# A change to a kernel

A Trainium2 kernel in raw Bass. Each change is traced through the code before it is run; then its result is given, and at the end why.

## The inputs

From the reference program:

~~~python
kernel_name = 'mk_gnn_preln_d4_gnn_r64_4281f3'
~~~

The reference program's inputs, by name, type and shape:

~~~text
x: float32 [100000, 64]
src: int32 [50000]
dst: int32 [50000]
edge_attr_16: float32 [50000, 16]
edge_type_4: int32 [50000]
edge_weight1: float32 [50000, 1]
node_type_2: int32 [100000]
L0_gnn_w1_l: float32 [64, 128]
L0_gnn_w1_r: float32 [64, 128]
L0_gnn_w1_e: float32 [1, 128]
L0_gnn_att1: float32 [8, 16]
L0_gnn_b1: float32 [128]
L0_gnn_w2_l: float32 [128, 128]
L0_gnn_w2_r: float32 [128, 128]
L0_gnn_w2_e: float32 [1, 128]
L0_gnn_att2: float32 [2, 64]
L0_gnn_b2: float32 [64]
L0_gnn_wc: float32 [64, 64]
L0_gnn_bc: float32 [64]
L0_gnn_ln_g: float32 [64]
L0_gnn_ln_b: float32 [64]
L0_gnn_wr: float32 [64, 64]
L0_gnn_br: float32 [64]
L0_gnn_lnr_g: float32 [64]
L0_gnn_lnr_b: float32 [64]
L1_gnn_W: float32 [64, 64]
L1_gnn_a: float32 [1, 128]
L2_gnn_weight: float32 [8, 64, 64]
L2_gnn_w_comp: float32 [16, 8]
L2_gnn_bias: float32 [1, 64]
L3_gnn_W_l: float32 [64, 64]
L3_gnn_b_l: float32 [64]
L3_gnn_W_r: float32 [64, 64]
L3_gnn_b_r: float32 [64]
L3_gnn_W_e: float32 [16, 64]
L3_gnn_att: float32 [4, 16]
L3_gnn_bias: float32 [64]
L3_gnn_gamma: float32 [64]
L3_gnn_beta: float32 [64]
~~~

## The kernel

This version passes the check below. Parts that the changes do not touch are left out, as marked.

~~~python
from contextlib import ExitStack
import concourse.bass as bass
from concourse import mybir
ALU = mybir.AluOpType
ACT = mybir.ActivationFunctionType
F32 = mybir.dt.float32
I32 = mybir.dt.int32
BF16 = mybir.dt.bfloat16
X = mybir.AxisListType.X
P = 128
N, D = 100000, 64
E = 50000
CH = 512
J = CH // P
NCH = -(-E // CH)
EP = NCH * CH
EF = EP // P
U = 2
# ... lines 19 to 28 left out
class Chain:
    def __init__(self, eng, sem, per_step):
        self.eng, self.sem, self.per = eng, sem, per_step
    def at(self, it):
        self.base, self.n = it * self.per, 0
    def __call__(self, ins):
        self.n += 1
        ins.then_inc(self.sem, 1)
        self.eng.wait_ge(self.sem, self.base + self.n)
    def done(self):
        assert self.n == self.per, (self.n, self.per)
def steps(eng, body, last=NIT):
    body(0, True)
    with eng.Fori(1, last) as it:
        body(it, False)
def hold(eng, turn, *waits):
    for sem, value in waits:
        eng.wait_ge(sem, value)
        eng.sem_inc(turn, 1)
def rows(dram, n):
# ... lines 49 to 54 stand in the diff
    return dram[bass.ds(n * CH, CH)].unsqueeze(0).partition_broadcast(parts)
def flow(eng, stages, total=NCH, slots=2):
    stages = [(s[0], s[1], total if len(s) < 3 else s[2]) for s in stages]
    lag = max(s for s, _, _ in stages)
    first = -(-(lag + slots) // slots) * slots
    last = total // slots * slots
    def step(t):
        for s, fn, chunks in stages:
            n = t - s
            if 0 <= n < chunks:
                fn(n, n % slots, n // slots, n >= slots)
    for t in range(first):
        step(t)
    with eng.Fori(first // slots, last // slots) as i:
        for u in range(slots):
            for s, fn, _ in stages:
                n = i * slots + (u - s)
                fn(n, (u - s) % slots, i + (u - s) // slots, True)
    for t in range(last, total + lag):
        step(t)
def later(n, least=1):
    return not isinstance(n, int) or n >= least
def chunks_of(k, slots, total=NCH):
    return len(range(k, total, slots))
def bcast(ap, n):
    return ap.unsqueeze(2).to_broadcast([ap.shape[0], ap.shape[1], n])
class Mem:
# ... lines 82 to 89 left out
    def sb(self, name, shape, dt=F32):
        return self.ctx.enter_context(self.nc.sbuf_tensor(f"{self.tag}_{name}", shape, dt))
    def ps(self, name, shape, dt=F32):
        return self.ctx.enter_context(self.nc.psum_tensor(f"{self.tag}_{name}", shape, dt))
    def sem(self, name):
        self.semaphores.append(self.nc.alloc_semaphore(f"{self.tag}_{name}"))
        return self.semaphores[-1]
    def sems(self, name, n=U):
        return [self.sem(f"{name}{i}") for i in range(n)]
def setup_block(nc, a, T, C):
    with ExitStack() as ctx:
# ... lines 101 to 109 left out
        fn = m.sb("fn", [P, EF])
        st = m.sb("st", [P, EF])
# ... lines 112 to 181 left out
        def _(sp):
# ... lines 183 to 207 left out
            for dram, sbt in ((T["SRC"], srci), (T["DST"], dstg), (T["SCAT"], scat), (T["POS"], pos), (T["START"], st),
                              (T["KEEP"], keep), (T["ENDM"], en), (T["ET"], etf)):
                sp.dma_start(full(dram), sbt[:, :]).then_inc(stores, 16)
# ... lines 211 to 218 left out
            sp.dma_start(T["EA"][16:18, :].rearrange("a (b c) -> a b c", c=CH * 7),
                         ones[:, :].unsqueeze(1).to_broadcast([2, NCH // 7, CH * 7])).then_inc(stores, 16)
# ... lines 221 to 225 left out
            sp.dma_start(T["SSRC"][0:1].unsqueeze(0), minus[:, :]).then_inc(stores, 16)
# ... lines 227 to 229 left out
        def _(act):
            act.wait_ge(pads, 1)
            n = 0
            def load(dst, src):
                act.dma_start(dst, src).then_inc(wl, 16)
                return 1
# ... lines 236 to 251 left out
            for name, key in (("lng", "L0_gnn_ln_g"), ("lnb", "L0_gnn_ln_b"), ("lrg", "L0_gnn_lnr_g"), ("lrb", "L0_gnn_lnr_b"),
                              ("gamma", "L3_gnn_gamma"), ("beta", "L3_gnn_beta"), ("bias3", "L3_gnn_bias")):
                n += load(C[name][:, :], a[key].unsqueeze(0).partition_broadcast(P))
            n += load(C["bias2"][:, :], a["L2_gnn_bias"].partition_broadcast(P))
            for name, w, b in (("wca", "L0_gnn_wc", "L0_gnn_bc"), ("wra", "L0_gnn_wr", "L0_gnn_br")):
                n += load(C[name][0:D, :], a[w])
                n += load(C[name][D:D + 1, :], a[b].unsqueeze(0))
# ... lines 259 to 265 stand in the diff
                    n += load(C["cstk"][32 * r + 8 * q:32 * r + 8 * q + 8, 16 * q:16 * q + 16], comp)
            for name, key, H, W in (("att1b", "L0_gnn_att1", 8, 16), ("att2b", "L0_gnn_att2", 2, 64), ("att3b", "L3_gnn_att", 4, 16)):
                for h in range(H):
                    n += load(C[name][h * W:(h + 1) * W, h:h + 1], a[key][h].unsqueeze(1))
            act.wait_ge(wl, 16 * n)
PART_OPS = 5
def three_parts(nc, ch, x, parts, rest):
# ... lines 273 to 278 left out
def index_block(nc, a, T, C):
    with ExitStack() as ctx:
# ... lines 281 to 283 left out
        s_in, s_sc = m.sems("in"), m.sems("sc")
        lpt, ntt, tab = (m.sb(x, [P, NTAB], I32) for x in ("lpt", "ntt", "tab"))
        s_nt, s_tl, s_tc, s_tab, s_clr = (m.sem(x) for x in "nt tl tc tab clr".split())
        NTF = N // NTAB
        turn = m.sem("turn")
# ... lines 289 to 298 left out
        s_sort, s_seed, s_cl, s_ld, s_tq, s_tp, s_tr, sorted_, s_so = (
            m.sem(x) for x in "sort seed cl ld tq tp tr sorted so".split())
# ... lines 301 to 303 left out
        def _(sp):
            def positions(it, first):
                for k in range(U):
                    if not first:
                        sp.wait_ge(s_sc[k], 16 * J * it)
                    sp.dma_start(si[k][:, :], words(T["SCAT"], it * U + k)).then_inc(s_in[k], 16)
                    sp.dma_start(pv[k][:, :], words(T["POS"], it * U + k)).then_inc(s_in[k], 16)
            sp.wait_ge(s_clr, 1)
            sp.dma_start(ntt[0:NTF, :], a["node_type_2"][0:NTF * NTAB].rearrange("(p f) -> p f", f=NTAB)).then_inc(s_nt, 16)
            sp.dma_start(ntt[NTF:NTF + 1, 0:N - NTF * NTAB], a["node_type_2"][NTF * NTAB:N].unsqueeze(0)).then_inc(s_nt, 16)
# ... lines 314 to 405 left out
                        last = nc.tensor.transpose(bank[:, b * P:(b + 1) * P], tile_[:, b * P:(b + 1) * P], C["ident"][:, :])
                last.then_inc(s_tp, 1)
        @block.scalar
        def _(act):
            act.wait_ge(s_cl, 1)
            act.dma_start(srcs[0:full, :], a["src"][0:full * SF].rearrange("(p f) -> p f", f=SF)).then_inc(s_ld, 16)
            act.dma_start(srcs[full:full + 1, 0:E - full * SF], a["src"][full * SF:E].unsqueeze(0)).then_inc(s_ld, 16)
            for n, cur in enumerate(current_at_turns()):
                act.wait_ge(s_tp, n + 1)
                nc.scalar.activation(key[cur][:, :], bk[:, :], ACT.Copy)
                nc.scalar.activation(pay[cur][:, :], bp[:, :], ACT.Copy).then_inc(s_tr, 1)
def positions_block(nc, T):
    with ExitStack() as ctx:
        m = Mem(nc, ctx, "po")
        full = lambda t: t.rearrange("(p f) -> p f", f=EF)
# ... lines 421 to 427 stand in the diff
        def _(sp):
# ... lines 429 to 449 stand in the diff
def row_moments(nc, x, bn):
    for g in range(x.shape[1]):
        last = nc.vector.bn_stats(bn[:, g, :], x[:, g, :])
    return last
def norm_factors(nc, ch, bn, sm, ready):
    v = nc.vector
    me, ve, mo, vo = (bn[:, :, i] for i in (1, 2, 4, 5))
    mean2, t1, t2, var, y = (sm[:, i, :] for i in range(5))
    v.tensor_tensor(mean2, me, mo, ALU.add)
    v.tensor_tensor(t2, ve, vo, ALU.add)
    ch(v.tensor_tensor(t1, me, mo, ALU.subtract))
    ch(v.tensor_tensor(var, t1, t1, ALU.mult))
    ch(v.scalar_tensor_tensor(t1, var, 16.0, t2, ALU.mult, ALU.add))
    ch(v.tensor_scalar(var, t1, 1.0 / D, EPS, ALU.mult, ALU.add))
    ch(v.tensor_scalar(t1.bitcast(I32), var.bitcast(I32), 1, None, ALU.logical_shift_right))
    ch(v.tensor_scalar(y.bitcast(I32), t1.bitcast(I32), -1.0, RSQRT_SEED, ALU.mult, ALU.add))
    for _ in range(3):
        ch(v.tensor_tensor(t1, y, y, ALU.mult))
        ch(v.scalar_tensor_tensor(t2, t1, -0.5, var, ALU.mult, ALU.mult))
        ch(v.scalar_tensor_tensor(y, t2, 1.5, y, ALU.add, ALU.mult))
    v.scalar_tensor_tensor(sm[:, 5, :], mean2, -0.5, y, ALU.mult, ALU.mult).then_inc(ready, 1)
def gat_block(nc, a, T, C, tag, H, R, wide):
    with ExitStack() as ctx:
        m = Mem(nc, ctx, tag)
        W = P if wide else D
        SL = 4
        L = 2 if wide else 3
        slots = range(SL)
        NE = 18 if tag == "g" else 9
        ix = [m.sb(f"ix{k}", [P, 2, J], I32) for k in slots]
# ... lines 480 to 482 left out
        hT = [m.sb(f"hT{k}", [P, CH]) for k in slots]
# ... lines 484 to 497 left out
        if not wide:
            bn = m.sb("bn", [P, J * 2, 6])
            sm = m.sb("sm", [P, 6, J * 2])
            hn = [m.sb(f"hn{k}", [P, J, 2, D]) for k in slots]
# ... lines 502 to 504 left out
        if tag == "g":
            xb = [m.sb(f"xb{k}", [P, J, 2, D]) for k in slots]
        bT, bZ, bX, bS, bF0, bF1, bF2, bO = (m.ps(f"bank{b}", [P, CH]) for b in range(8))
        s_ix, s_g, s_xb, s_ext, s_start, s_st, s_xst = (m.sems(x, SL) for x in "ix g xb ext start st xst".split())
# ... lines 509 to 511 left out
        split = lambda t: t.rearrange("r (p j) -> r p j", j=J)
# ... lines 513 to 672 left out
        def _(act):
# ... lines 674 to 695 left out
            def features(n, k, q, old):
# ... lines 697 to 701 left out
                else:
                    f(xl[k][:, :], bZ[D:P, :] if tag == "g" else bX[:, :], ACT.Identity,
                      bias=C["bl3" if tag == "g" else "b1"][:, 0:1]).then_inc(S["xl"], 1)
# ... lines 705 to 738 left out
        def _(pe):
            mm, tr = nc.tensor.matmul, nc.tensor.transpose
            wz, we, att, sel = ((C["wz1"], C["we1p"], C["att1b"], C["sel8"]) if tag == "a" else
                                (None, C["we2p"], C["att2b"], C["sel2"]) if tag == "b" else
                                (C["wz3"], C["we3"], C["att3b"], C["sel4"]))
            def turn(n, k, q, old):
# ... lines 745 to 758 left out
                last.then_inc(S["hT"], 1)
# ... lines 760 to 779 left out
            def factors(n, k, q, old):
# ... lines 781 to 784 left out
                mm(bF1[0:R, :], sel[:, :], ex[k][:, 1, :], start=True, stop=True).then_inc(S["b"], 1)
# ... lines 786 to 798 left out
            flow(pe, stages, slots=SL)
def weights_block(nc, T, C):
    with ExitStack() as ctx:
        m = Mem(nc, ctx, "we")
        ab = m.sb("ab", [D, 2, P])
        pi = m.sb("pi", [P, 1], I32)
        p5 = m.sb("p5", [P, 1], I32)
# ... lines 806 to 812 stand in the diff
        s_ch, s_parts = m.sem("ch"), m.sem("parts")
        block = ctx.enter_context(nc.Block())
        @block.sync
        def _(sp):
            sp.wait_ge(s_ch, 1 + PART_OPS)
            for l, name in enumerate(("we1p", "we2p")):
                for row in range(9):
                    sp.dma_start(C[name][row:row + 1, :], parts[row // 3][0:1, l * P:(l + 1) * P]).then_inc(s_parts, 16)
# ... lines 821 to 825 left out
        def _(dve):
            v = nc.vector
            ch = Chain(dve, s_ch, 1 + PART_OPS)
            ch.at(0)
            v.tensor_copy(wrow[:, 0:P], C["we1"][:, :])
            ch(v.tensor_copy(wrow[:, P:2 * P], C["we2"][:, :]))
            three_parts(nc, ch, wrow, parts, rest)
            for q in range(2):
                last = v.tensor_copy(ab[:, q, :], C["a1"][:, q:q + 1].to_broadcast([D, P]))
            last.then_inc(s_ab, 1)
# ... lines 836 to 842 stand in the diff
            v.tensor_copy(C["w1t"][:, :], pt[:, :])
            v.tensor_copy(C["wft"][:, :, :], pf[:, :, :]).then_inc(s_end, 1)
        @block.tensor
        def _(pe):
            pe.wait_ge(s_ab, 1)
# ... lines 848 to 855 stand in the diff
        m = Mem(nc, ctx, "m")
        SL = 4
        four, two = range(SL), range(2)
        hr = [m.sb(f"hr{k}", [P, J, D]) for k in four]
        h = [m.sb(f"h{k}", [D + 1, CH]) for k in four]
        g1T = [m.sb(f"g1T{k}", [D + 1, CH]) for k in four]
        bn = m.sb("bn", [P, 2 * J, 6])
        sm = m.sb("sm", [P, 6, 2 * J])
        xn = [[m.sb(f"xn{l}{k}", [P, J, D]) for k in four] for l in two]
        xs = [[m.sb(f"xs{l}{k}", [P, J, D]) for k in four] for l in two]
# ... lines 866 to 870 left out
        s_hr, s_st = m.sems("hr", SL), m.sems("st", SL)
        s_th, s_h = m.sem("th"), m.sem("h")
        s_mm, s_xn, s_sc, s_g, s_bn = ([m.sem(f"{x}{l}") for l in two] for x in "mm xn sc g bn".split())
        s_t, s_gT, s_d1, s_one, s_pturn, s_f, s_chn = (m.sem(x) for x in "t gT d1 one pturn f chn".split())
        s_chs = [m.sem(f"chs{l}") for l in two]
# ... lines 876 to 878 left out
        def _(sp):
            def load(n, k, q, old):
                if old:
                    sp.wait_ge(s_th, n - SL + 1)
                sp.dma_start(hr[k][:, :, :], rows(T["HR"], n)).then_inc(s_hr[k], 16)
            flow(sp, [(0, load)], slots=SL)
        @block.tensor
        def _(pe):
# ... lines 887 to 892 left out
                    last = nc.tensor.transpose(ph[k % 2][:, j * P:(j + 1) * P], hr[k][:, j, :], C["ident"][:, :])
                last.then_inc(s_th, 1)
            def first(n, k, q, old):
                pe.wait_ge(s_h, n + 1)
# ... lines 897 to 902 left out
            def turn(n, k, q, old):
# ... lines 904 to 907 left out
                    last = nc.tensor.transpose(pt[k % 2][:, j * P:(j + 1) * P], g[0][k][:, j, :], C["ident"][:, :])
# ... lines 909 to 919 left out
        def _(dve):
# ... lines 921 to 929 left out
            def moments(l):
                def fn(n, k, q, old):
                    dve.wait_ge(s_mm[l], n + 1)
                    row_moments(nc, pa[l][k % 2], bn[:, l * J:(l + 1) * J, :]).then_inc(s_bn[l], 1)
                    dve.wait_ge(s_bn[l], n + 1)
# ... lines 935 to 944 left out
            def scale(l):
                gb, bb = (C[x][:, :].unsqueeze(1).to_broadcast([P, J, D]) for x in gain[l])
                def fn(n, k, q, old):
                    gains[l].at(n)
                    dve.wait_ge(s_xn[l], n + 1)
                    if old:
                        dve.wait_ge(s_g[l], n - SL + 1)
                    gains[l](v.tensor_tensor(xs[l][k][:, :, :], xn[l][k][:, :, :], gb, ALU.mult))
                    v.tensor_tensor(xs[l][k][:, :, :], xs[l][k][:, :, :], bb, ALU.add).then_inc(s_sc[l], 1)
                    gains[l].done()
# ... lines 955 to 971 left out
                def fn(n, k, q, old):
                    act.wait_ge(s_f, n + 1 + 3 * l)
                    if old:
                        act.wait_ge(s_sc[l], n - SL + 1)
                    for j in range(J):
                        last = f(xn[l][k][:, j, :], pa[l][k % 2][:, j, :], ACT.Identity,
                                 bias=sm[:, 5, l * J + j:l * J + j + 1], scale=sm[:, 4, l * J + j:l * J + j + 1])
                    last.then_inc(s_xn[l], 1)
                return fn
            def gelu(l):
                def fn(n, k, q, old):
                    act.wait_ge(s_sc[l], n + 1)
                    if old:
                        act.wait_ge(s_d1, n - SL + 1)
                    f(g[l][k][:, :, :], xs[l][k][:, :, :], ACT.Gelu).then_inc(s_g[l], 1)
# ... lines 987 to 1002 left out
        two = range(2)
        ix = [m.sb(f"ix{k}", [P, 2, J], I32) for k in two]
        dg = [m.sb(f"dg{k}", [P, J, 2, D]) for k in two]
        xb = [m.sb(f"xb{k}", [P, J, 2, D]) for k in two]
        xs = [m.sb(f"xs{k}", [P, J, 2, D]) for k in two]
        hn = [m.sb(f"hn{k}", [P, J, 2 * D]) for k in two]
# ... lines 1009 to 1011 left out
        bn = m.sb("bn", [P, J * 2, 6])
        sm = m.sb("sm", [P, 6, J * 2])
        s_ix, s_g, s_ld, s_dd, s_hs, s_es = (m.sems(x, 2) for x in "ix g ld dd hs es".split())
        s_xs, s_f, s_hn, s_e, s_ch, s_che, s_turn = (m.sem(x) for x in "xs f hn e ch che turn".split())
# ... lines 1016 to 1019 left out
            def load(n, k, q, old):
                if old:
                    sp.wait_ge(s_g[k], NG * q)
                sp.dma_start(ix[k][:, 0, :], words(T["PSRC"], n)).then_inc(s_ix[k], 16)
                sp.dma_start(ix[k][:, 1, :], words(T["PDST"], n)).then_inc(s_ix[k], 16)
                if old:
                    sp.wait_ge(s_xs, n - 1)
                sp.dma_start(xb[k][:, :, :, :], rows(T["XSD"], n).rearrange("p j (s d) -> p j s d", s=2)
                             ).then_inc(s_ld[k], 16)
# ... lines 1029 to 1095 left out
        SL = 4
        ix = [m.sb(f"ix{k}", [P, J], I32) for k in range(SL)]
        val = [m.sb(f"val{k}", [P, J]) for k in range(SL)]
        s_ix, s_g, s_st = (m.sems(x, SL) for x in "ix g st".split())
        s_turn = m.sem("turn")
# ... lines 1101 to 1104 left out
            def load(n, k, q, old):
                if old:
                    sp.wait_ge(s_g[k], 16 * J * q)
                sp.dma_start(ix[k][:, :], words(T["EID"], n)).then_inc(s_ix[k], 16)
                if not gather:
                    sp.dma_start(val[k][:, :], words(T["SA"], n)).then_inc(s_ix[k], 16)
# ... lines 1111 to 1147 left out
        s_ld, s_st, s_ch, s_pe, s_up, s_ex, s_exd = (m.sem(x) for x in "ld st ch pe up ex exd".split())
# ... lines 1149 to 1162 left out
                    last = nc.tensor.transpose(prow[:, q, :], col[:, q:q + 1], C["ident"][:, :])
# ... lines 1164 to 1166 left out
                nc.tensor.transpose(pcol[:, :], carry[:, lo:lo + P], C["ident"][0:1, 0:1]).then_inc(s_pe, 1)
# ... lines 1168 to 1180 left out
            ch(v.tensor_scalar(B["last"][:, :], B["nlast"][:, :], -1.0, BIG, ALU.add, ALU.mult))
# ... lines 1182 to 1211 left out
def mix_block(nc, T, C):
    with ExitStack() as ctx:
        m = Mem(nc, ctx, "e")
        SL = 4
        four = range(SL)
        hs = [m.sb(f"hs{k}", [P, J, D]) for k in four]
        al = [m.sb(f"al{k}", [P, J]) for k in four]
        kp = [m.sb(f"kp{k}", [D, CH]) for k in four]
        dd = [m.sb(f"dd{k}", [P, J, D]) for k in four]
        mg = [m.sb(f"mg{k}", [P, J, D]) for k in four]
        ag = [m.sb(f"ag{k}", [D, CH]) for k in four]
# ... lines 1223 to 1228 left out
        s_ld, s_st = m.sems("ld", SL), m.sems("st", SL)
        s_mg, s_t, s_ag, s_w, s_ng, s_ex, s_o, s_ch, s_clear, s_pturn = (
            m.sem(x) for x in "mg t ag w ng ex o ch clear pturn".split())
        block = ctx.enter_context(nc.Block())
        split = lambda t: t.rearrange("r (p j) -> r p j", j=J)
        @block.sync
        def _(sp):
            def load(n, k, q, old):
                if old:
                    sp.wait_ge(s_o, n - SL + 1)
                for dst, src in ((hs[k][:, :, :], rows(T["HS"], n)), (al[k][:, :], words(T["AL"], n)),
                                 (kp[k][:, :], line(T["KEEP"], n, D)), (dd[k][:, :, :], rows(T["D1D"], n))):
                    sp.dma_start(dst, src).then_inc(s_ld[k], 16)
            flow(sp, [(0, load)], slots=SL)
        @block.vector
        def _(dve):
# ... lines 1245 to 1255 left out
            def sums(n, k, q, old):
# ... lines 1257 to 1261 left out
                v.tensor_tensor_scan(ag[k][:, :], kp[k][:, :], pt[k % 2][:, :], ag[(k - 1) % SL][:, CH - 1:CH],
                                     ALU.mult, ALU.add).then_inc(s_ag, 1)
# ... lines 1264 to 1266 left out
            def result(n, k, q, old):
# ... lines 1268 to 1270 left out
                if old:
                    dve.wait_ge(s_st[k], 16 * q)
                v.scalar_tensor_tensor(o[k][:, :, :], t[k][:, :, :], -1.0, dd[k][:, :, :], ALU.add, ALU.add
                                       ).then_inc(s_o, 1)
# ... lines 1275 to 1277 left out
        def _(pe):
            def turn(n, k, q, old):
# ... lines 1280 to 1283 left out
                    last = nc.tensor.transpose(split(pt[k % 2][:, :])[:, :, j], mg[k][:, j, :], C["ident"][:, :])
                last.then_inc(s_t, 1)
            def project(n, k, q, old):
                pe.wait_ge(s_ag, n + 1)
                if old:
                    pe.wait_ge(s_o, n - SL + 1)
                for j in range(J):
                    last = nc.tensor.matmul(pw[k][:, j, :], split(ag[k][:, :])[:, :, j], C["w1t"][:, :],
                                            start=True, stop=True)
# ... lines 1293 to 1295 left out
        def _(act):
# ... lines 1297 to 1299 left out
            def store(n, k, q, old):
                act.wait_ge(s_o, n + 1)
                act.dma_start(rows(T["D2"], n), o[k][:, :, :]).then_inc(s_st[k], 16)
            flow(act, [(4, store), (3, exponents)], slots=SL)
            for k in four:
                act.wait_ge(s_st[k], 16 * chunks_of(k, SL))
            act.dma_start(T["D2"][SENT:SENT + 1, :], T["D1"][SENT:SENT + 1, :]).then_inc(s_st[0], 16)
            act.wait_ge(s_st[0], 16 * chunks_of(0, SL) + 16)
# ... lines 1308 to 1477 stand in the diff
        m = Mem(nc, ctx, "fs")
        s_a, s_d = m.sem("a"), m.sem("d")
        block = ctx.enter_context(nc.Block())
        @block.vector
        def _(dve):
            nc.vector.tensor_tensor(C["c3row"][:, :], C["c3row"][:, :], C["bias2"][0:1, :], ALU.add).then_inc(s_a, 1)
        @block.sync
        def _(sp):
            sp.wait_ge(s_a, 1)
            sp.dma_start(T["D3"][SENT:SENT + 1, :], C["c3row"][:, :]).then_inc(s_d, 16)
            sp.wait_ge(s_d, 16)
            sp.dma_start(C["c3"][:, :], T["D3"][SENT].unsqueeze(0).partition_broadcast(P)).then_inc(s_d, 16)
            sp.wait_ge(s_d, 32)
def batch_block(nc, T, C):
    F = 56
    NC = EF // F
    with ExitStack() as ctx:
        m = Mem(nc, ctx, "bn")
        em = m.sb("em", [P, EF])
        ag = [m.sb(f"ag{i}", [P, F, D]) for i in range(2)]
        q = [m.sb(f"q{i}", [P, F, D]) for i in range(2)]
        sq = [m.sb(f"sq{i}", [P, F, D]) for i in range(2)]
        part = m.sb("part", [P, 2, NC, D])
        tot = m.sb("tot", [P, 2, D])
        t = m.sb("t", [P, 6, D])
        ps = m.ps("ps", [P, 2 * D])
        s_em, s_q, s_sq, s_r, s_ch, s_pe = (m.sem(x) for x in "em q sq r ch pe".split())
        s_ld = m.sems("ld", 2)
# ... lines 1506 to 1508 left out
        def _(sp):
            sp.dma_start(em[:, :], T["ENDM"].rearrange("(p f) -> p f", f=EF)).then_inc(s_em, 16)
            for c in range(NC):
                if c >= 2:
                    sp.wait_ge(s_q, c - 1)
                sp.dma_start(ag[c % 2][:, :, :], ag_v[:, c * F:(c + 1) * F, :]).then_inc(s_ld[c % 2], 16)
# ... lines 1515 to 1561 left out
            ch(v.tensor_tensor(C["k1"][:, :], y, C["gamma"][:, :], ALU.mult))
            ch(v.tensor_tensor(t1, mean, C["bias3"][:, :], ALU.add))
            ch(v.tensor_tensor(t2, C["bias3"][:, :], t1, ALU.subtract))
            ch(v.tensor_tensor(t1, t2, C["k1"][:, :], ALU.mult))
            ch(v.tensor_tensor(C["k0"][:, :], t1, C["beta"][:, :], ALU.add))
def nodes_block(nc, a, out, C):
    G = 20
    NR = P * G
    NF = N // NR
    PT = (N - NF * NR) // G
    SL = 3
    assert NF % SL == 0 and (NF * P + PT) * G == N
    with ExitStack() as ctx:
        m = Mem(nc, ctx, "n")
        x, x3, h, t, gl, y = ([m.sb(f"{name}{k}", [P, G, D]) for k in range(SL)] for name in "x x3 h t gl y".split())
        bn = m.sb("bn", [P, G, 6])
        sm = m.sb("sm", [P, 6, G])
        s_ld, s_st = m.sems("ld", SL), m.sems("st", SL)
        s_x3, s_f, s_h, s_t, s_gl, s_y, s_ch = (m.sem(q) for q in "x3 f h t gl y ch".split())
        block = ctx.enter_context(nc.Block())
        parts = lambda n: PT if isinstance(n, int) and n == NF else P
# ... lines 1583 to 1589 left out
            def load(n, k, q, old):
                if old:
                    sp.wait_ge(s_x3, n - SL + 1)
                sp.dma_start(x[k][0:parts(n), :, :], rows_of(a["x"], n)).then_inc(s_ld[k], 16)
# ... lines 1594 to 1601 left out
                nc.gpsimd.tensor_tensor(x3[k][0:np_, :, :], x[k][0:np_, :, :], bc("c3", np_), ALU.add).then_inc(s_x3, 1)
# ... lines 1603 to 1621 left out
                v.tensor_tensor(t[k][0:np_, :, :], h[k][0:np_, :, :], bc("k0", np_), ALU.add).then_inc(s_t, 1)
# ... lines 1623 to 1630 left out
        def _(act):
            f = nc.scalar.activation
            def normed(n, k, q, old):
# ... lines 1634 to 1637 left out
                for g in range(G):
                    last = f(h[k][0:np_, g, :], x3[k][0:np_, g, :], ACT.Relu,
                             bias=sm[0:np_, 5, g:g + 1], scale=sm[0:np_, 4, g:g + 1])
# ... lines 1641 to 1647 left out
            def store(n, k, q, old):
# ... lines 1649 to 1654 left out
def targets_block(nc, T, out, C):
    with ExitStack() as ctx:
        m = Mem(nc, ctx, "o")
        SL = 4
        four = range(SL)
        ix = [m.sb(f"ix{k}", [P, J], I32) for k in four]
        ag, h, x3, t1, t2, t3, gl, y = ([m.sb(f"{n}{k}", [P, J, D]) for k in four] for n in
                                        "ag h x3 t1 t2 t3 gl y".split())
        s_ld, s_sc = m.sems("ld", SL), m.sems("sc", SL)
        s_t, s_gl, s_y, s_ch, s_turn, s_spturn = (m.sem(q) for q in "t gl y ch turn spturn".split())
        block = ctx.enter_context(nc.Block())
        @block.sync
        def _(sp):
            def load(n, k, q, old):
                if old:
                    hold(sp, s_spturn, (s_y, n - SL + 1), (s_sc[k], 16 * J * q))
                for dst, src in ((ix[k][:, :], words(T["SCAT"], n)), (ag[k][:, :, :], rows(T["AG"], n)),
                                 (h[k][:, :, :], rows(T["HN3"], n)), (x3[k][:, :, :], rows(T["X3"], n))):
                    sp.dma_start(dst, src).then_inc(s_ld[k], 16)
            flow(sp, [(0, load)], slots=SL)
        @block.vector
        def _(dve):
            v = nc.vector
            ch = Chain(dve, s_ch, 2)
            k1, k0 = (C[w][:, :].unsqueeze(1).to_broadcast([P, J, D]) for w in ("k1", "k0"))
# ... lines 1680 to 1686 left out
            def result(n, k, q, old):
# ... lines 1688 to 1693 left out
        def _(act):
            def gelu(n, k, q, old):
                act.wait_ge(s_t, n + 1)
# ... lines 1697 to 1699 left out
        def _(pool):
# ... lines 1701 to 1707 left out
            for k in four:
                pool.wait_ge(s_sc[k], 16 * J * chunks_of(k, SL))
# ... lines 1710 to 1715 left out
def program(nc, a, out):
    T = {}
    def table(name, shape, dt=F32):
        T[name] = nc.dram_tensor(f"t_{name}", shape, dt, kind="Internal").ap()
# ... lines 1720 to 1726 left out
    table("EA", [18, EP])
    table("XSD", [EP, 2 * D])
    table("SSRC", [SORTED + 2])
    table("EID", [SORTED], I32)
    table("EL", [SORTED])
    table("AL", [SORTED])
    table("H1", [EP, P])
# ... lines 1734 to 1740 stand in the diff
        C = {name: m.sb(name, shape) for name, shape in (
            ("ident", [P, P]), ("sel8", [8, P]), ("sel2", [2, P]), ("sel4", [4, D]), ("att1b", [P, 8]),
            ("att2b", [P, 2]), ("att3b", [D, 4]), ("ones_row", [1, P]), ("wz1", [P, P]), ("we1", [1, P]),
            ("wl2", [P, P]), ("wr2", [P, P]), ("we2", [1, P]), ("wz3", [P, P]), ("we3", [18, P]), ("b1", [P, 1]),
            ("b2", [D, 1]),
# ... lines 1746 to 1753 stand in the diff
        weights_block(nc, T, C)
        index_block(nc, a, T, C)
        gat_block(nc, a, T, C, "a", 8, P, False)
        positions_block(nc, T)
        gat_block(nc, a, T, C, "b", 2, P, True)
        mlp_block(nc, T, C)
# ... lines 1760 to 1787 left out
~~~

## The check

Each version is built for the chip and then run in the instruction-level simulator with its race detector on. The run must end, and the outputs must be finite and agree with the reference within bounds. A version can fail by a data race, a semaphore race, a deadlock, NaN or inf, wrong values, a read of memory that it has not written, or a refusal by the build. The simulator fills memory that was never written with NaN and refuses most reads of bytes that still belong to an earlier tile. The race detector takes semaphore waits and drains, with what follows from them, as order. Queue order serves between TensorE's matmuls and transposes, except in the row-tile case below; on another engine it does not order a compute instruction's write after an earlier compute instruction's read, whatever the distance. It also counts as data races, when nothing orders them, two engines on one PSUM bank and 32-partition quadrant, reads included; two matmuls from different row tiles of one tiling mode into one bank and quadrant; and two Pool instructions in which different Q7 cores both read or both write the same 16 partitions, the cores being counted from each operand's start partition. A wait on an engine's compute instruction covers its earlier compute instructions. Most reads of SBUF or PSUM bytes last written under another tensor's name are refused, padding included.

## Change 1, to the kernel above

~~~diff
--- before.py
+++ after.py
@@ -49,6 +49,12 @@
     return dram[bass.ds(n * CH, CH), :].rearrange("(p j) d -> p j d", j=J)
 def words(dram, n):
     return dram[bass.ds(n * CH, CH)].rearrange("(p j) -> p j", j=J)
+def rows_of_two(dram, n):
+    return dram[bass.ds(n * 2 * CH, 2 * CH), :].rearrange("(u p j) d -> p u j d", u=2, j=J)
+def words_of_two(dram, n):
+    return dram[bass.ds(n * 2 * CH, 2 * CH)].rearrange("(u p j) -> p u j", u=2, j=J)
+def line_of_two(dram, n, parts):
+    return dram[bass.ds(n * 2 * CH, 2 * CH)].unsqueeze(0).partition_broadcast(parts)
 def cols(dram, n):
     return dram[:, bass.ds(n * CH, CH)]
 def line(dram, n, parts):
@@ -259,7 +265,9 @@
             n += load(C["w1"][:, :], a["L1_gnn_W"])
             for q in range(2):
                 n += load(C["a1"][:, q:q + 1], a["L1_gnn_a"][0, q * D:(q + 1) * D].unsqueeze(1))
-            n += load(C["wflat"][:, :, :], a["L2_gnn_weight"].rearrange("b i o -> (b i o)").rearrange("(q p i) -> p q i", p=P, i=D))
+            for q in range(4):
+                n += load(C["wflat"][:, q % 2, q // 2, :],
+                          a["L2_gnn_weight"].rearrange("b i o -> (b i o)").rearrange("(q p i) -> q p i", p=P, i=D)[q])
             comp = a["w_comp_t"]
             for r in range(4):
                 for q in range(4):
@@ -421,7 +429,7 @@
         raw = [m.sb(f"raw{i}", [P, EF], I32) for i in range(2)]
         at = [m.sb(f"at{i}", [P, EF], I32) for i in range(2)]
         kind = [m.sb(f"kind{i}", [P, EF], I32) for i in range(2)]
-        et, part, rel = (m.sb(x, [P, EF]) for x in ("et", "part", "rel"))
+        et, ks, rel = (m.sb(x, [P, EF]) for x in ("et", "ks", "rel"))
         s_ld, s_ch, s_done, s_st = (m.sem(x) for x in "ld ch done st".split())
         block = ctx.enter_context(nc.Block())
         @block.sync
@@ -429,21 +437,21 @@
             for t, name in ((raw[0], "VSRC"), (raw[1], "VDST"), (et, "ET")):
                 sp.dma_start(t[:, :], full(T[name])).then_inc(s_ld, 16)
             sp.wait_ge(s_done, 1)
-            for t, name in ((at[0], "PSRC"), (at[1], "PDST"), (rel, "REL")):
+            for t, name in ((at[0], "PSRC"), (at[1], "PDST"), (rel, "REL"), (ks, "KS")):
                 sp.dma_start(full(T[name]), t[:, :]).then_inc(s_st, 16)
-            sp.wait_ge(s_st, 48)
+            sp.wait_ge(s_st, 64)
         @block.vector
         def _(dve):
             v = nc.vector
-            ch = Chain(dve, s_ch, 2)
+            ch = Chain(dve, s_ch, 1)
             ch.at(0)
             dve.wait_ge(s_ld, 48)
             for i in range(2):
                 v.tensor_scalar(at[i][:, :], raw[i][:, :], 1, None, ALU.logical_shift_right)
                 last = v.tensor_scalar(kind[i][:, :], raw[i][:, :], 1, None, ALU.bitwise_and)
             ch(last)
-            ch(v.scalar_tensor_tensor(part[:, :], kind[0][:, :], 8.0, et[:, :], ALU.mult, ALU.add))
-            v.scalar_tensor_tensor(rel[:, :], kind[1][:, :], 4.0, part[:, :], ALU.mult, ALU.add).then_inc(s_done, 1)
+            v.tensor_copy(ks[:, :], kind[0][:, :])
+            v.scalar_tensor_tensor(rel[:, :], kind[1][:, :], 4.0, et[:, :], ALU.mult, ALU.add).then_inc(s_done, 1)
             ch.done()
 LN_OPS = 15
 RSQRT_SEED = float(0x5F3759DF)
@@ -806,7 +814,7 @@
         s_ab, s_iota, s_p5, s_pe, s_end = (m.sem(x) for x in "ab iota p5 pe end".split())
         pw = m.ps("pw", [P, P])
         pt = m.ps("pt", [D, D])
-        pf = m.ps("pf", [D, 4, P])
+        pf = m.ps("pf", [P, 2, P])
         wrow = m.sb("wrow", [1, 2 * P])
         parts = [m.sb(f"part{i}", [1, 2 * P], BF16) for i in range(3)]
         rest = [m.sb(f"rest{i}", [1, 2 * P]) for i in range(2)]
@@ -836,7 +844,7 @@
             dve.wait_ge(s_iota, 1)
             v.tensor_scalar(p5[:, :], pi[:, :], 5, None, ALU.logical_shift_right).then_inc(s_p5, 1)
             dve.wait_ge(s_p5, 1)
-            for q in range(4):
+            for q in range(2):
                 v.tensor_scalar(C["relp"][:, q:q + 1], p5[:, :], float(4 * q), None, ALU.add)
             dve.wait_ge(s_pe, 1)
             v.tensor_copy(C["wb"][:, :], pw[:, :])
@@ -848,8 +856,8 @@
             for q in range(2):
                 nc.tensor.matmul(pw[:, q * D:(q + 1) * D], ab[:, q, :], C["w1"][:, :], start=True, stop=True)
             nc.tensor.transpose(pt[:, :], C["w1"][:, :], C["ident"][0:D, 0:D])
-            for q in range(4):
-                last = nc.tensor.transpose(pf[:, q, :], C["wflat"][:, q, :], C["ident"][:, :])
+            for q in range(2):
+                last = nc.tensor.transpose(pf[:, q, :], C["wflat"][:, q, :, :].rearrange("p c i -> p (c i)"), C["ident"][:, :])
             last.then_inc(s_pe, 1)
 def mlp_block(nc, T, C):
     with ExitStack() as ctx:
@@ -1308,170 +1316,198 @@
 def relation_block(nc, T, C):
     with ExitStack() as ctx:
         m = Mem(nc, ctx, "f")
-        two = range(2)
-        ix = [m.sb(f"ix{k}", [P, J], I32) for k in two]
-        dg = [m.sb(f"dg{k}", [P, J, D]) for k in two]
-        xb = [m.sb(f"xb{k}", [P, J, D]) for k in two]
-        xs = [m.sb(f"xs{k}", [P, J, D]) for k in two]
-        hn = [m.sb(f"hn{k}", [P, J, D]) for k in two]
-        hT = [m.sb(f"hT{k}", [D, CH]) for k in two]
-        rl = [m.sb(f"rl{k}", [P, CH]) for k in two]
-        kp = [m.sb(f"kp{k}", [D, CH]) for k in two]
-        d2 = [m.sb(f"d2{k}", [P, J, D]) for k in two]
-        d2b = [m.sb(f"d2b{k}", [P, J, D]) for k in two]
-        sel = [[m.sb(f"sel{k}{g}", [P, CH]) for g in range(4)] for k in two]
-        ag = [m.sb(f"ag{k}", [D, CH]) for k in two]
-        o = [m.sb(f"o{k}", [P, J, D]) for k in two]
+        SL = 4
+        NB = NCH // 2
+        G = 2 * J
+        four, two = range(SL), range(2)
+        ix = [m.sb(f"ix{k}", [P, 2, J], I32) for k in four]
+        dg = [m.sb(f"dg{k}", [P, 2, J, D]) for k in four]
+        xb = [m.sb(f"xb{k}", [P, 2, J, D]) for k in four]
+        ks = [m.sb(f"ks{k}", [P, 2, J]) for k in four]
+        xs = [m.sb(f"xs{k}", [P, 2, J, D]) for k in two]
+        hn = [m.sb(f"hn{k}", [P, 2, J, 2, D]) for k in two]
+        hT = [m.sb(f"hT{k}", [P, 2, CH]) for k in two]
+        rl = [m.sb(f"rl{k}", [P, 2, CH]) for k in two]
+        kp = [m.sb(f"kp{k}", [D, 2, CH]) for k in two]
+        d2 = [m.sb(f"d2{k}", [P, 2, J, D]) for k in two]
+        d2b = m.sb("d2b", [P, 2, J, D])
+        sel = [[[m.sb(f"sel{k}{u}{g}", [P, CH]) for g in two] for u in two] for k in two]
+        ag = [m.sb(f"ag{k}", [D, 2, CH]) for k in two]
+        o = [m.sb(f"o{k}", [P, 2, J, D]) for k in two]
         srow = m.sb("srow", [1, D])
-        bn = m.sb("bn", [P, J, 6])
-        sm = m.sb("sm", [P, 6, J])
-        b_turn = m.ps("turn", [P, CH])
-        b_v = [m.ps(f"v{g}", [P, CH]) for g in range(4)]
-        b_m = [m.ps(f"m{k}", [P, CH]) for k in two]
-        b_back = m.ps("back", [P, CH])
-        s_ix, s_g, s_xb, s_rl, s_kp, s_d2, s_st = (m.sems(x, 2) for x in "ix g xb rl kp d2 st".split())
-        s_xs, s_f, s_hn, s_t, s_h, s_v, s_sel, s_m, s_ag, s_b, s_o, s_ch, s_cho, s_turn, s_end, s_pturn = (
-            m.sem(x) for x in "xs f hn t h v sel m ag b o ch cho turn end pturn".split())
+        bn = m.sb("bn", [P, G, 6])
+        sm = m.sb("sm", [P, 6, G])
+        by_kind = m.sb("bykind", [P, 2, 2, G])
+        b_turn = [m.ps(f"turn{u}", [P, CH]) for u in two]
+        b_v = [m.ps(f"v{g}", [P, CH]) for g in two]
+        b_m = [m.ps(f"m{u}", [P, CH]) for u in two]
+        b_back = [m.ps(f"back{k}", [P, 2, J, D]) for k in two]
+        s_ix, s_g, s_xb = (m.sems(x, SL) for x in "ix g xb".split())
+        s_rl, s_kp, s_d2, s_st = (m.sems(x, 2) for x in "rl kp d2 st".split())
+        s_xs, s_n, s_f, s_hn, s_t, s_h, s_v, s_sel, s_m, s_ag, s_b, s_o, s_ch, s_cho, s_turn, s_end, s_pturn = (
+            m.sem(x) for x in "xs n f hn t h v sel m ag b o ch cho turn end pturn".split())
         block = ctx.enter_context(nc.Block())
         split = lambda t: t.rearrange("r (p j) -> r p j", j=J)
+        counted = lambda n, k, q: 2 * q + k // 2 + 1
         @block.sync
         def _(sp):
             def load(n, k, q, old):
                 if old:
-                    sp.wait_ge(s_g[k], 16 * J * q)
-                sp.dma_start(ix[k][:, :], words(T["PSRC"], n)).then_inc(s_ix[k], 16)
-                if old:
-                    sp.wait_ge(s_xs, n - 1)
-                sp.dma_start(xb[k][:, :, :], rows(T["XSD"], n)[:, :, 0:D]).then_inc(s_xb[k], 16)
+                    sp.wait_ge(s_g[k], 16 * G * q)
+                sp.dma_start(ix[k][:, :, :], words_of_two(T["PSRC"], n)).then_inc(s_ix[k], 16)
+                if old:
+                    sp.wait_ge(s_f, n - SL + 1)
+                for u in two:
+                    sp.dma_start(xb[k][:, u, :, :], rows_of_two(T["XSD"], n)[:, u, :, 0:D]).then_inc(s_xb[k], 16)
+                sp.dma_start(ks[k][:, :, :], words_of_two(T["KS"], n)).then_inc(s_xb[k], 16)
             def relations(n, k, q, old):
-                if old:
+                if later(n, 2):
                     sp.wait_ge(s_sel, 4 * (n - 1))
-                sp.dma_start(rl[k][:, :], line(T["REL"], n, P)).then_inc(s_rl[k], 16)
+                sp.dma_start(rl[k % 2][:, :, :].rearrange("p u c -> p (u c)"), line_of_two(T["REL"], n, P)).then_inc(s_rl[k % 2], 16)
             def keeps(n, k, q, old):
-                if old:
-                    sp.wait_ge(s_ag, n - 1)
-                sp.dma_start(kp[k][:, :], line(T["KEEP"], n, D)).then_inc(s_kp[k], 16)
+                if later(n, 2):
+                    sp.wait_ge(s_ag, 2 * (n - 1))
+                sp.dma_start(kp[k % 2][:, :, :].rearrange("p u c -> p (u c)"), line_of_two(T["KEEP"], n, D)).then_inc(s_kp[k % 2], 16)
             def before(n, k, q, old):
-                if old:
+                if later(n, 2):
                     sp.wait_ge(s_o, n - 1)
-                sp.dma_start(d2[k][:, :, :], rows(T["D2"], n)).then_inc(s_d2[k], 16)
-            flow(sp, [(0, load), (4, before), (3, keeps), (1, relations)])
+                sp.dma_start(d2[k % 2][:, :, :, :], rows_of_two(T["D2"], n)).then_inc(s_d2[k % 2], 16)
+            flow(sp, [(0, load), (3, before), (2, keeps), (1, relations)], total=NB, slots=SL)
         @block.gpsimd
         def _(pool):
             def gather(n, k, q, old):
                 hold(pool, s_turn, (s_ix[k], 16 * (q + 1)))
                 if old:
-                    hold(pool, s_turn, (s_xs, n - 1))
-                for j in range(J):
-                    nc.gpsimd.indirect_dma_start(
-                        dg[k][:, j, :], None, T["D2"],
-                        bass.IndirectOffsetOnAxis(ap=ix[k][:, j:j + 1], axis=0)).then_inc(s_g[k], 16)
-            flow(pool, [(0, gather)])
+                    hold(pool, s_turn, (s_xs, n - SL + 1))
+                for u in two:
+                    for j in range(J):
+                        nc.gpsimd.indirect_dma_start(
+                            dg[k][:, u, j, :], None, T["D2"],
+                            bass.IndirectOffsetOnAxis(ap=ix[k][:, u, j:j + 1], axis=0)).then_inc(s_g[k], 16)
+            flow(pool, [(0, gather)], total=NB, slots=SL)
         @block.vector
         def _(dve):
             v = nc.vector
             for k in two:
-                last = v.memset(ag[k][:, :], 0.0)
+                last = v.memset(ag[k][:, :, :], 0.0)
             last.then_inc(s_end, 1)
             dve.wait_ge(s_end, 1)
-            ch, cho = Chain(dve, s_ch, 1 + LN_OPS), Chain(dve, s_cho, 1)
-            b2 = C["bias2"][:, :].unsqueeze(1).to_broadcast([P, J, D])
+            ch, cho = Chain(dve, s_ch, 2 + LN_OPS), Chain(dve, s_cho, 1)
+            b2 = C["bias2"][:, :].unsqueeze(1).to_broadcast([P, G, D])
+            flat = lambda t: t.rearrange("p u j d -> p (u j) d")
             def norm(n, k, q, old):
                 ch.at(n)
-                dve.wait_ge(s_g[k], 16 * J * (q + 1))
-                dve.wait_ge(s_xb[k], 16 * (q + 1))
-                if old:
+                dve.wait_ge(s_g[k], 16 * G * (q + 1))
+                dve.wait_ge(s_xb[k], 48 * (q + 1))
+                if later(n, 2):
                     dve.wait_ge(s_hn, n - 1)
-                v.tensor_tensor(xs[k][:, :, :], dg[k][:, :, :], xb[k][:, :, :], ALU.add).then_inc(s_xs, 1)
+                v.tensor_tensor(xs[k % 2][:, :, :, :], dg[k][:, :, :, :], xb[k][:, :, :, :], ALU.add).then_inc(s_xs, 1)
                 dve.wait_ge(s_xs, n + 1)
-                ch(row_moments(nc, xs[k], bn))
+                ch(row_moments(nc, flat(xs[k % 2][:, :, :, :]), bn))
+                norm_factors(nc, ch, bn, sm, s_n)
+                dve.wait_ge(s_n, n + 1)
                 if later(n):
                     dve.wait_ge(s_hn, n)
-                norm_factors(nc, ch, bn, sm, s_f)
+                of_source = ks[k][:, :, :].rearrange("p u j -> p (u j)").unsqueeze(1).to_broadcast([P, 2, G])
+                ch(v.tensor_tensor(by_kind[:, 1, :, :], sm[:, 4:6, :], of_source, ALU.mult))
+                v.tensor_tensor(by_kind[:, 0, :, :], sm[:, 4:6, :], by_kind[:, 1, :, :], ALU.subtract).then_inc(s_f, 1)
                 ch.done()
             def select(n, k, q, old):
-                dve.wait_ge(s_rl[k], 16 * (q + 1))
-                if old:
-                    dve.wait_ge(s_m, n - 1)
-                for g in range(4):
-                    dve.wait_ge(s_v, n * 4 + g + 1)
-                    v.scalar_tensor_tensor(sel[k][g][:, :], rl[k][:, :], C["relp"][:, g:g + 1], b_v[g][:, :],
-                                           ALU.is_equal, ALU.mult).then_inc(s_sel, 1)
+                dve.wait_ge(s_rl[k % 2], 16 * counted(n, k, q))
+                for u in two:
+                    if later(n, 2):
+                        dve.wait_ge(s_m, 2 * (n - 2) + u + 1)
+                    for g in two:
+                        dve.wait_ge(s_v, 4 * n + 2 * u + g + 1)
+                        v.scalar_tensor_tensor(sel[k % 2][u][g][:, :], rl[k % 2][:, u, :], C["relp"][:, g:g + 1], b_v[g][:, :],
+                                               ALU.is_equal, ALU.mult).then_inc(s_sel, 1)
             def sums(n, k, q, old):
-                dve.wait_ge(s_m, n + 1)
-                dve.wait_ge(s_kp[k], 16 * (q + 1))
-                if later(n):
-                    dve.wait_ge(s_ag, n)
-                if old:
+                dve.wait_ge(s_kp[k % 2], 16 * counted(n, k, q))
+                if later(n, 2):
                     dve.wait_ge(s_b, n - 1)
-                v.tensor_tensor_scan(ag[k][:, :], kp[k][:, :], b_m[k][0:D, :], ag[1 - k][:, CH - 1:CH],
-                                     ALU.mult, ALU.add).then_inc(s_ag, 1)
+                for u in two:
+                    dve.wait_ge(s_m, 2 * n + u + 1)
+                    before = ag[1 - k % 2][:, 1, CH - 1:CH] if u == 0 else ag[k % 2][:, 0, CH - 1:CH]
+                    if u or later(n):
+                        dve.wait_ge(s_ag, 2 * n + u)
+                    v.tensor_tensor_scan(ag[k % 2][:, u, :], kp[k % 2][:, u, :], b_m[u][0:D, :], before,
+                                         ALU.mult, ALU.add).then_inc(s_ag, 1)
             def result(n, k, q, old):
                 cho.at(n)
-                dve.wait_ge(s_d2[k], 16 * (q + 1))
-                cho(v.tensor_tensor(d2b[k][:, :, :], d2[k][:, :, :], b2, ALU.add))
+                dve.wait_ge(s_d2[k % 2], 16 * counted(n, k, q))
+                if later(n):
+                    dve.wait_ge(s_o, n)
+                cho(v.tensor_tensor(flat(d2b[:, :, :, :]), flat(d2[k % 2][:, :, :, :]), b2, ALU.add))
                 dve.wait_ge(s_b, n + 1)
-                if old:
-                    dve.wait_ge(s_st[k], 16 * q)
-                v.tensor_tensor(o[k][:, :, :], d2b[k][:, :, :],
-                                b_back[:, 0:J * D].rearrange("p (j d) -> p j d", j=J), ALU.add).then_inc(s_o, 1)
+                if later(n, 2):
+                    dve.wait_ge(s_st[k % 2], 16 * (counted(n, k, q) - 1))
+                v.tensor_tensor(o[k % 2][:, :, :, :], d2b[:, :, :, :], b_back[k % 2][:, :, :, :], ALU.add).then_inc(s_o, 1)
                 cho.done()
-            flow(dve, [(5, result), (4, sums), (1, norm), (2, select)])
+            flow(dve, [(4, result), (3, sums), (1, norm), (2, select)], total=NB, slots=SL)
         @block.tensor
         def _(pe):
             def turn(n, k, q, old):
                 hold(pe, s_pturn, (s_hn, n + 1))
+                for u in two:
+                    if later(n):
+                        hold(pe, s_pturn, (s_h, 2 * (n - 1) + u + 1))
+                    for j in range(J):
+                        last = nc.tensor.transpose(split(b_turn[u][:, :])[:, :, j],
+                                                   hn[k % 2][:, u, j, :, :].rearrange("p c d -> p (c d)"), C["ident"][:, :])
+                    last.then_inc(s_t, 1)
+            def vectors(n, k, u):
+                pe.wait_ge(s_h, 2 * n + u + 1)
+                for g in two:
+                    if u or later(n):
+                        pe.wait_ge(s_sel, 4 * n + 2 * u + g - 1)
+                    nc.tensor.matmul(b_v[g][:, :], C["wft"][:, g, :], hT[k % 2][:, u, :], start=True, stop=True).then_inc(s_v, 1)
+            def compose(n, k, u):
                 if later(n):
-                    hold(pe, s_pturn, (s_h, n))
-                for j in range(J):
-                    last = nc.tensor.transpose(split(b_turn[0:D, :])[:, :, j], hn[k][:, j, :], C["ident"][:, :])
-                last.then_inc(s_t, 1)
-            def vectors(n, k, q, old):
-                pe.wait_ge(s_h, n + 1)
-                for g in range(4):
-                    if later(n):
-                        pe.wait_ge(s_sel, n * 4 + (g - 3))
-                    nc.tensor.matmul(b_v[g][:, :], C["wft"][:, g, :], hT[k][:, :], start=True, stop=True).then_inc(s_v, 1)
-            def compose(n, k, q, old):
-                if old:
-                    pe.wait_ge(s_ag, n - 1)
-                for g in range(4):
-                    pe.wait_ge(s_sel, n * 4 + g + 1)
-                    last = nc.tensor.matmul(b_m[k][0:D, :], C["cstk"][:, :], sel[k][g][:, :],
-                                            start=(g == 0), stop=(g == 3))
+                    pe.wait_ge(s_ag, 2 * (n - 1) + u + 1)
+                for g in two:
+                    pe.wait_ge(s_sel, 4 * n + 2 * u + g + 1)
+                    last = nc.tensor.matmul(b_m[u][0:D, :], C["cstk"][:, :], sel[k % 2][u][g][:, :],
+                                            start=(g == 0), stop=(g == 1))
                 last.then_inc(s_m, 1)
             def turn_back(n, k, q, old):
-                hold(pe, s_pturn, (s_ag, n + 1))
-                if later(n):
-                    hold(pe, s_pturn, (s_o, n))
-                for j in range(J):
-                    last = nc.tensor.transpose(b_back[:, j * D:(j + 1) * D], split(ag[k][:, :])[:, :, j],
-                                               C["ident"][0:D, 0:D])
+                hold(pe, s_pturn, (s_ag, 2 * n + 2))
+                if later(n, 2):
+                    hold(pe, s_pturn, (s_o, n - 1))
+                for u in two:
+                    for j in range(J):
+                        last = nc.tensor.transpose(b_back[k % 2][:, u, j, :], split(ag[k % 2][:, u, :])[:, :, j],
+                                                   C["ident"][0:D, 0:D])
                 last.then_inc(s_b, 1)
-            flow(pe, [(2, turn), (3, compose), (2, vectors), (4, turn_back)])
+            first_half, second_half = ((lambda n, k, q, old, fn=fn, u=u: fn(n, k, u)) for fn, u in ((vectors, 0), (vectors, 1)))
+            first_sum, second_sum = ((lambda n, k, q, old, u=u: compose(n, k, u)) for u in two)
+            flow(pe, [(2, turn), (2, first_half), (3, first_sum), (2, second_half), (3, second_sum), (3, turn_back)],
+                 total=NB, slots=SL)
         @block.scalar
         def _(act):
             f = nc.scalar.activation
             def normed(n, k, q, old):
                 act.wait_ge(s_f, n + 1)
-                if old:
-                    act.wait_ge(s_t, n - 1)
-                for j in range(J):
-                    last = f(hn[k][:, j, :], xs[k][:, j, :], ACT.Relu, bias=sm[:, 5, j:j + 1], scale=sm[:, 4, j:j + 1])
+                if later(n, 2):
+                    act.wait_ge(s_t, 2 * (n - 1))
+                for g in range(G):
+                    for c in two:
+                        last = f(hn[k % 2][:, g // J, g % J, c, :], xs[k % 2][:, g // J, g % J, :], ACT.Relu,
+                                 bias=by_kind[:, c, 1, g:g + 1], scale=by_kind[:, c, 0, g:g + 1])
                 last.then_inc(s_hn, 1)
             def turned(n, k, q, old):
-                act.wait_ge(s_t, n + 1)
-                if old:
-                    act.wait_ge(s_v, 4 * (n - 1))
-                f(hT[k][:, :], b_turn[0:D, :], ACT.Copy).then_inc(s_h, 1)
+                for u in two:
+                    act.wait_ge(s_t, 2 * n + u + 1)
+                    if later(n, 2):
+                        act.wait_ge(s_v, 4 * (n - 2) + 2 * u + 2)
+                    f(hT[k % 2][:, u, :], b_turn[u][:, :], ACT.Copy).then_inc(s_h, 1)
             def store(n, k, q, old):
                 act.wait_ge(s_o, n + 1)
-                act.dma_start(rows(T["D3"], n), o[k][:, :, :]).then_inc(s_st[k], 16)
-            flow(act, [(2, turned), (1, normed), (5, store)])
+                act.dma_start(rows_of_two(T["D3"], n), o[k % 2][:, :, :, :]).then_inc(s_st[k % 2], 16)
+            flow(act, [(2, turned), (1, normed), (4, store)], total=NB, slots=SL)
             for k in two:
-                act.wait_ge(s_st[k], 16 * (NCH // 2))
+                act.wait_ge(s_st[k], 16 * chunks_of(k, 2, NB))
             act.dma_start(srow[:, :], T["D2"][SENT:SENT + 1, :]).then_inc(s_st[0], 16)
-            act.wait_ge(s_st[0], 16 * (NCH // 2) + 16)
+            act.wait_ge(s_st[0], 16 * chunks_of(0, 2, NB) + 16)
             f(C["c3row"][:, :], srow[:, :], ACT.Copy).then_inc(s_end, 1)
             act.wait_ge(s_end, 2)
     with ExitStack() as ctx:
@@ -1734,7 +1770,7 @@
     table("HR", [EP, D])
     for name in ("D1", "D2", "D3", "D1D", "HS", "AG", "X3", "HN3"):
         table(name, [EP, D])
-    for name in ("SE", "SA", "REL"):
+    for name in ("SE", "SA", "REL", "KS"):
         table(name, [EP])
     with ExitStack() as ctx:
         m = Mem(nc, ctx, "c")
@@ -1746,8 +1782,8 @@
             ("b1row", [1, P]), ("brow", [1, P]), ("cstk", [P, D]), ("ones_sq", [P, P]),
             ("lng", [P, D]), ("lnb", [P, D]), ("lrg", [P, D]), ("lrb", [P, D]), ("gamma", [P, D]), ("beta", [P, D]),
             ("bias3", [P, D]), ("bias2", [P, D]), ("wca", [D + 1, D]), ("wra", [D + 1, D]), ("w1", [D, D]),
-            ("a1", [D, 2]), ("wflat", [P, 4, D]), ("w1t", [D, D]), ("wb", [P, P]), ("wft", [D, 4, P]),
-            ("relp", [P, 4]), ("c3row", [1, D]), ("c3", [P, D]), ("k1", [P, D]), ("k0", [P, D]), ("bl3", [D, 1]))}
+            ("a1", [D, 2]), ("wflat", [P, 2, 2, D]), ("w1t", [D, D]), ("wb", [P, P]), ("wft", [P, 2, P]),
+            ("relp", [P, 2]), ("c3row", [1, D]), ("c3", [P, D]), ("k1", [P, D]), ("k0", [P, D]), ("bl3", [D, 1]))}
         for name in ("we1p", "we2p"):
             C[name] = m.sb(name, [9, P], BF16)
         setup_block(nc, a, T, C)
~~~

### Trace

1. Hunks in order.
 - Helpers `rows_of_two`, `words_of_two`, `line_of_two` take 1024 edges at a time.
 - `wflat` becomes [P,2,2,D], filled by four DMAs on `wl`.
 - `positions_block`: `part` goes, `ks` comes, `rel` loses the 8*kind0 term, chain 2 to 1, `s_st` wait 48 to 64.
 - `weights_block`: `pf` becomes [P,2,P], with two transposes; `relp` has two columns.
 - `relation_block`: blocks of two chunks, NB = 49, SL = 4; new `ks`, `by_kind`, `s_n`; PSUM turn×2, v×2, m×2, back×2; all five engine streams rewritten.
 - `program`: table `KS`, new shapes of `wflat`, `wft`, `relp`.

2. Helpers. NCH = ceil(50000/512) = 98, EP = 50176, NB = 49, and 49*1024 = 50176, so every slice stays inside its table. "(u p j) d -> p u j d" puts edge u*512+4p+j at [p,u,j], which matches columns 4p+j as `split` reads them.

3. Weights. Before, v group g used flat rows 128g+p, with rel = 8*kind0+4*kind1+et and g = 2*kind0+kind1. Now q = 2c+g' lands at `wflat[:, q % 2, q // 2, :]`, and the transpose of "p (c i)" gives `wft[(c i), g', p]`. The contraction runs over 128 rows with c = kind0, and `rel` is matched against p5+4g'. The mapping agrees. `n += load(...)` counts each DMA, so `act.wait_ge(wl, 16 * n)` holds.

4. `pf` is 1 KiB in each partition, and each transpose is [128,128] with the full identity. Could `pf` now share a bank with `pw` or `pt`, with a conflict? All writers are PE, each group is start=True on its own, and DVE reads only after `dve.wait_ge(s_pe, 1)`. K=64 and K=128 matmuls are not row tiles of one mode. No fault appears.

5. `positions_block`. `ch(last)` is the one chained step, so `ch.done()` sees 1 == 1. `tensor_copy(ks, kind[0])` follows that wait. `s_done` sits on the later `rel` instruction, and a wait on it covers the copy. Four stores give 64. `KS` is therefore written before `relation_block` reads it.

6. Space in `relation_block`. dg 8192, xb 8192, xs 4096, hn 8192, hT 8192, rl 8192, kp 8192, d2 4096, d2b 2048, sel 16384, ag 8192, o 4096, small ones about 1 KiB: about 87 KiB in each partition, well under the limit. PSUM is 8 tensors of 2 KiB, which is exactly 8 banks.

7. Loads and gathers. `xb` is reused after `s_f >= n-3`, which follows the reads of both `xb` and `ks`. `s_xb` rises by 48 per use and the wait is `48 * (q + 1)`. `ix` is reused after 16*8*q on `s_g[k]`. For n = 4q+k, `counted` is n//2+1: n = 5 (k=1, q=1) gives 3, the third use of slot 1. The counts agree.

8. `norm`. Does the next block overwrite `sm` while `by_kind` still reads it? The wait `dve.wait_ge(s_xs, n + 1)` is on a later DVE instruction, and a wait covers the earlier ones. `by_kind` is rewritten only after `s_hn >= n`. With ks = 1, by_kind[0] is sm - sm = 0 and relu gives 0, so the stacked operand is right.

9. Order of the streams. `flow` calls the stages of a step in list order. At step t:
 - DVE: result(t-4), sums(t-3), norm(t-1), select(t-2).
 - PE: turn(t-2), vectors(t-2,0), compose(t-3,0), vectors(t-2,1), compose(t-3,1), turn_back(t-3).
 Can PE and DVE wait on each other here?

10. t = 2. PE: turn(0), then vectors(0,0) without a select wait, so `s_v` = 2. vectors(0,1) waits `s_sel >= 4*0+2+g-1`, which is 1 and then 2. DVE has no sums at this step. It does norm(1), then select(0), whose u=0 half needs `s_v` 1 and 2 and gives `s_sel` = 2. PE goes on, `s_v` reaches 4, and select(0) ends with `s_sel` = 4. This step completes.

11. t = 3, DVE: sums(0) comes first. u=0 waits `s_m >= 1`; u=1 waits `dve.wait_ge(s_m, 2 * n + u + 1)`, which is 2. Only after that come norm(2) and select(1).

12. t = 3, PE: turn(1) needs `s_hn` 2 and `s_h` 1 and 2, all available. vectors(1,0) waits `s_sel >= 3` and 4, met by select(0). compose(0,0) waits `s_sel` 1 and 2 and raises `s_m` to 1. Next is vectors(1,1): `pe.wait_ge(s_sel, 4 * n + 2 * u + g - 1)` with n=1, u=1, g=0 is 5. The count stands at 4, and the fifth increment is the first instruction of select(1).

13. select(1) stands behind sums(0) in the DVE stream, and sums(0) wants `s_m` = 2. That increment belongs to compose(0,1), which stands behind vectors(1,1) in the PE stream. Can anything else raise either semaphore? `s_m` is incremented only in `compose`, `s_sel` only in `select`. Can PE pass a blocked wait? The Trainium skill says matmuls start and complete in program order and only weight loads are pulled ahead, so compose(0,1) cannot overtake. The cycle is closed whatever the timing.

14. The removed order does not have it: the old PE list ran all of `compose` for the earlier chunk before `vectors` of the next, so `s_m` did not depend on the next select.

15. The rest, briefly. `turned` and `normed` have consistent thresholds. The default arguments bind `fn` and `u` in the lambdas. `chunks_of(k, 2, NB)` gives 25 and 24, right for 49 blocks.

16. Weighing. The operands, space, table writes and counts up to step t = 3 hold, and no race was found before that point. The PE/DVE cycle at t = 3 is certain on every schedule: PE waits for `s_sel` 5, DVE for `s_m` 2. The forecast is a deadlock in `relation_block`.

Verdict before the run: it deadlocks (chance of passing: 3 in 100).

### Result

The version deadlocked.

~~~text
DeadlockException: Deadlock detected!
simulate(): machine quiescent with 21 timeline(s) still parked — deadlock:
  Core 0: DVE waits for PE, PE waits for DVE.
  The program has branches, so an instruction said to be still to come may never run.
  Core 0: DVE is stuck at I-12923 (EventSemaphore, just before kernel.py:1433): f_m (Sem128) is 1 and must be >= 2. PE I-14128 (Matmult, kernel.py:1469) would add 1, but comes 3 instructions after I-14122, where PE is stuck; 24 more instructions would add to it.
  Core 0: PE is stuck at I-14122 (Matmult, kernel.py:1463): f_sel (Sem127) is 4 and must be >= 5. DVE I-12979 (TensorScalarPtr, kernel.py:1422) would add 1, but comes 34 instructions after I-12923, where DVE is stuck; 47 more instructions would add to it.
  Core 0: PL is stuck at I-12687 (EventSemaphore, just after kernel.py:1384): f_ix1 (Sem101) is 16 and must be >= 32. SP I-12311 (DMACopy, kernel.py:1357) would add 16, but comes 2 instructions after I-12307, where SP is stuck; 1 more instruction would add to it.
  Core 0: SP is stuck at I-12307 (DMACopy, kernel.py:1370): f_ag (Sem129) is 1 and must be >= 2. DVE I-12924 (TensorScalarPtr, kernel.py:1433) would add 1, but comes 1 instruction after
~~~

## Trying a fix

Step 13 found it: `f_sel` at 4 of 5 is `vectors(1,1)`, `f_m` at 1 of 2 is `sums(0)`. Either stream could move. Putting `sums` behind `select` in the DVE list breaks the cycle and keeps the change's interleaved PE order. The message is cut at SP.

~~~diff
--- before.py
+++ after.py
@@ -1444,5 +1444,5 @@
                 v.tensor_tensor(o[k % 2][:, :, :, :], d2b[:, :, :, :], b_back[k % 2][:, :, :, :], ALU.add).then_inc(s_o, 1)
                 cho.done()
-            flow(dve, [(4, result), (3, sums), (1, norm), (2, select)], total=NB, slots=SL)
+            flow(dve, [(4, result), (1, norm), (2, select), (3, sums)], total=NB, slots=SL)
         @block.tensor
         def _(pe):
~~~

At step t, `select(t-2)` needs only `vectors(t-2)` and `compose(t-4)`, so `s_sel` reaches what the second half awaits. `compose(t-3)` then uses selects and sums of step t-1, and `sums(t-3)` and `turn_back(t-3)` follow. SP and ACT waits still point to earlier work. Counts, buffers and space are unchanged. The main risk is a race or wrong value beyond t = 3 that the deadlock hid; the buffer reuse waits recount correctly. Chance of passing: 88 in 100.

The patched version passed the check.

The run confirms the reordered stages: the check ends without deadlock, race or wrong value, though the patched version was not run on a chip. The patch cures the fault and adds no wait. It gives up `sums` ahead of `norm` and `select`, so `turn_back` in the same step starts behind them. One word of the forecast is false: `select` needs not "only" `vectors` and `compose`, but also the load behind `dve.wait_ge(s_rl[k % 2], ...)`.

## Why change 1 failed

A wait is unsatisfiable when the increment it needs lies, in another engine's in-order stream, behind a wait on something later in its own. The rule comes from the code's streams; the Trainium skill says VectorE is strict FIFO and names unsatisfiable waits as a hang cause. Besides the PE order of step 14, `(4, sums)` protected the passing kernel: it lagged `(3, compose)` by a step. A chip would hang too (not run).

The trace in hindsight. The forecast was right, by the true cause, and steps 11 to 13 decided it. Recounted: step 6's buffers sum to 88064 bytes plus 1024 of small ones, 87 KiB; the thresholds of step 12 are 3, 4 and 5; `chunks_of` gives 25 and 24. The patched version, which changes only the order of DVE's stages, settles that the mapping in step 3, the `KS` store, the `by_kind` reads and the PSUM banks pass the check. The deciding steps rested on no left-out line; the order in step 5 also needs the call of `relation_block`, which is not printed.

To carry over. When a change reorders, splits or interleaves the stages of an engine, or shifts their lags, write out each engine's stream in order and check that no increment that a wait needs is queued behind another engine's wait for something later in the first engine's stream, directly or through further engines.
